# A change to a kernel

A Trainium2 kernel in Tile for eight cores. Each change is traced through the code before it is run; then its result is given, and at the end why.

## The inputs

From the reference program:

~~~python
kernel_name = 'mk_seq_preln_d1_jaxref_r8_412ad1'
_drawn_inputs = setup_float32
def setup_float32(seed: int=0):
    np.random.seed(seed)
    _w = jnp.asarray
    def _L0_attn_setup():
        import jax, jax.numpy as jnp
        import numpy as np
        HIDDEN = 256
        N_HEADS = 16
        HEAD_DIM = HIDDEN // N_HEADS
        def rotate_half(x):
            x1, x2 = jnp.split(x, 2, axis=-1)
            return jnp.concatenate([-x2, x1], axis=-1)
        key = jax.random.key(0)
        k0, k1, k2, k3, k4 = jax.random.split(key, 5)
        B, S = (1, 256)
        scale = 1.0 / np.sqrt(HIDDEN)
        return {'hidden_states': jax.random.normal(k0, (B, S, HIDDEN), dtype=jnp.float32), 'Wq': jax.random.normal(k1, (HIDDEN, HIDDEN), dtype=jnp.float32) * scale, 'Wk': jax.random.normal(k2, (HIDDEN, HIDDEN), dtype=jnp.float32) * scale, 'Wv': jax.random.normal(k3, (HIDDEN, HIDDEN), dtype=jnp.float32) * scale, 'Wo': jax.random.normal(k4, (HIDDEN, HIDDEN), dtype=jnp.float32) * scale, 'gate': jnp.zeros((1, N_HEADS, 1, 1), dtype=jnp.float32)}
    _L0_attn_in = _L0_attn_setup()
    def _L0_ffn_setup():
        import jax, jax.numpy as jnp
        import numpy as np
        B, S, H, F, E, K = (2, 128, 256, 688, 8, 2)
        key = jax.random.key(0)
        k0, k1, k2, k3, k4 = jax.random.split(key, 5)
        x = jax.random.normal(k0, (B, S, H), dtype=jnp.float32)
        router_w = jax.random.normal(k1, (E, H), dtype=jnp.float32) * 0.02
        gate_w = jax.random.normal(k2, (E, F, H), dtype=jnp.float32) * 0.02
        up_w = jax.random.normal(k3, (E, F, H), dtype=jnp.float32) * 0.02
        down_w = jax.random.normal(k4, (E, H, F), dtype=jnp.float32) * 0.02
        return {'x': x, 'router_w': router_w, 'gate_w': gate_w, 'up_w': up_w, 'down_w': down_w}
    _L0_ffn_in = _L0_ffn_setup()
    _d = {'L0_attn_hidden_states': _L0_attn_in['hidden_states'], 'L0_attn_Wq': _L0_attn_in['Wq'], 'L0_attn_Wk': _L0_attn_in['Wk'], 'L0_attn_Wv': _L0_attn_in['Wv'], 'L0_attn_Wo': _L0_attn_in['Wo'], 'L0_attn_gate': _L0_attn_in['gate'], 'L0_ffn_router_w': _L0_ffn_in['router_w'], 'L0_ffn_gate_w': _L0_ffn_in['gate_w'], 'L0_ffn_up_w': _L0_ffn_in['up_w'], 'L0_ffn_down_w': _L0_ffn_in['down_w']}
    _x0 = _d['L0_attn_hidden_states']
    _d['L0_attn_hidden_states'] = jax.random.normal(jax.random.fold_in(jax.random.key(0), 1), (1, 1024, 256), dtype=_x0.dtype)
    del _x0
    return _d
def setup_float32(seed=0):
    import zlib
    import numpy as np
    out = dict(_drawn_inputs(seed))
    spreads = {'L0_attn_gate': (0.0, 0.8)}
    factors = {'L0_ffn_router_w': 3.276,
     'L0_ffn_gate_w': 2.879,
     'L0_ffn_up_w': 2.855,
     'L0_ffn_down_w': 2.86}
    for name, (base, spread) in spreads.items():
        noise = np.random.default_rng([zlib.crc32(name.encode()), seed]).standard_normal(out[name].shape)
        drawn = base * np.exp(spread * noise) if base else spread * noise
        out[name] = jnp.asarray(drawn.astype(out[name].dtype))
    for name, factor in factors.items():
        out[name] = (out[name] * factor).astype(out[name].dtype)
    return out
def setup_inputs():
    return {k: jnp.asarray(v).astype(jnp.bfloat16) for k, v in setup_float32(0).items()}
~~~

## The kernel

This version passes the check below. Parts that the changes do not touch are left out, as marked.

~~~python
import ml_dtypes
import numpy as np
import concourse.bass as bass
import concourse.tile as tile
from concourse import mybir
F32 = mybir.dt.float32
BF = mybir.dt.bfloat16
ALU = mybir.AluOpType
AF = mybir.ActivationFunctionType
CORES = ("core_a", "core_b", "hbm")
GROUPS = [list(range(8))]
S, H, NH, HD, E, FF = 1024, 256, 16, 16, 8, 688
T = 128
NCH = 6
CH = [128] * 5 + [48]
CAP = 64
GU = 112
BOUND = 4.0 * 78.0
def input_shard_spec():
    return {
        "L0_attn_hidden_states": (None, CORES, None),
        "L0_ffn_gate_w": (CORES, None, None),
        "L0_ffn_up_w": (CORES, None, None),
        "L0_ffn_down_w": (CORES, None, None),
    }
def _rope_table():
    inv = (1.0 / np.float32(10000.0) ** (np.arange(0, H, 2, dtype=np.float32) / np.float32(H))).astype(np.float32)
    t = np.arange(S, dtype=np.float32)
    fr = (t[:, None] * inv[None, :]).astype(np.float32).astype(np.float64)
    c, s = np.cos(fr).T, np.sin(fr).T
    tab = np.stack([c, -s, s], axis=1)
    tab = tab.reshape(128, 3, 8, T).transpose(2, 0, 1, 3)
    return np.ascontiguousarray(tab).astype(ml_dtypes.bfloat16)
def _const_table():
    p = np.arange(128)
    ident = np.eye(128)
    mask8 = (p[:, None] // HD == np.arange(8)[None, :]).astype(np.float64)
    mask4 = ((p[:, None] // HD) % 4 == np.arange(4)[None, :]).astype(np.float64)
    tri = (p[:, None] < p[None, :]).astype(np.float64) - 256.0 * np.eye(128)
    iota = np.broadcast_to(np.arange(CAP) - 256.0, (128, CAP))
    return np.concatenate([ident, mask8, np.zeros((128, 8)), mask8, mask4, np.zeros((128, 4)), tri, iota], axis=1).astype(ml_dtypes.bfloat16)
def kernel(tc: tile.TileContext, ins: dict, outs: list) -> None:
# ... lines 43 to 47 left out
    with tc.sbuf_pool(name="sb", bufs=1) as sp, tc.sbuf_pool(name="wk", bufs=2) as wk, tc.psum_pool(name="ps", bufs=1) as pp:
        def mtile(name, shape=(128, 512), dt=F32):
            return pp.tile(list(shape), dt, tag="m", bufs=4, name=name)
        gw, uw, dw = ins["L0_ffn_gate_w"], ins["L0_ffn_up_w"], ins["L0_ffn_down_w"]
        wn = {n: sp.tile([128, 2, H], BF, name=f"wn_{n}") for n in "qkvo"}
        xt = sp.tile([128, H], BF, name="xt")
        cst = sp.tile([128, 288 + CAP], BF, name="cst")
        slot = cst[:, 160 : 288 + CAP]
        rope = sp.tile([128, 3, T], BF, name="rope")
        gate = sp.tile([128, NH], BF, name="gate")
        gn = sp.tile([128, NCH, H], BF, name="gn")
        un = sp.tile([128, NCH, H], BF, name="un")
        dn = sp.tile([128, 2, FF], BF, name="dn")
        rw_n = sp.tile([8, H], BF, name="rw_n")
        def wload(eng, n):
            eng.dma_start(out=wn[n][:], in_=ins[f"L0_attn_W{n}"].rearrange("(a p) h -> p a h", p=128))
        zz = sp.tile([128, 512], BF, name="zz")
        nc.vector.memset(zz[:], 0.0)
        nc.vector.memset(gn[32:64, 5], 0.0)
        nc.scalar.dma_start(out=cst[:], in_=cst_d[:])
        nc.sync.dma_start(out=xt[:], in_=x_d[0])
        wload(nc.sync, "k")
        wload(nc.scalar, "q")
        wload(nc.scalar, "v")
        nc.scalar.dma_start(out=gate[:], in_=ins["L0_attn_gate"].rearrange("a h b c -> a (h b c)").to_broadcast([128, NH]))
        pid = nc.sync.partition_id()
        nc.sync.dma_start(out=rope[:], in_=rope_d[bass.ds(pid, 1)].rearrange("a p c t -> (a p) c t"))
        for t_, d_ in ((gn, gw), (un, uw)):
            nc.sync.dma_start(out=t_[0:48, 5], in_=d_[0, 640:688])
        nc.sync.dma_start(out=dn[:], in_=dw[0].rearrange("(a p) f -> p a f", p=128))
        for t_, d_ in ((gn, gw), (un, uw)):
            nc.sync.dma_start(out=t_[:, 0:2], in_=d_[0, 0:256].rearrange("(c p) h -> p c h", p=128))
        nc.sync.dma_start(out=gn[:, 2:5], in_=gw[0, 256:640].rearrange("(c p) h -> p c h", p=128))
        def late_loads():
            for t_ in (un[:, 2, 0:1], wn["o"][:, 0, 0:1], rw_n[:, 0:1]):
                nc.vector.memset(t_, 0.0)
            nc.sync.dma_start(out=un[:, 2:5], in_=uw[0, 256:640].rearrange("(c p) h -> p c h", p=128))
            wload(nc.sync, "o")
            nc.sync.dma_start(out=rw_n[:], in_=ins["L0_ffn_router_w"][:, :])
        ident = cst[:, 0:128]
        mask8 = cst[:, 128:136]
        mask = sp.tile([128, 4, T], BF, name="mask")
        tab = sp.tile([128, 4], F32, name="tab")
        nc.vector.memset(tab[:, 0:2], 0.0)
        nc.vector.memset(tab[:, 2:3], -0.5)
        nc.scalar.activation(out=tab[:, 1:2], in_=tab[:, 0:1], func=AF.Exp)
        va = sp.tile([128, NH, 17], BF, name="va")
        nc.vector.memset(va[:, :, 16:17], 1.0)
        last_piece = sp.tile([128, 2 * GU + H], BF, name="last_piece")
        nc.vector.memset(last_piece[:], 0.0)
        kt_all = [sp.tile([128, 8, T], BF, name=f"kt_all{j}") for j in range(2)]
        va_all = sp.tile([128, 8, NH * 17], BF, name="va_all")
        mb_all = sp.tile([128, 8, 36], BF, name="mb_all")
        pw = [4 * CH[c] + H for c in range(NCH - 1)] + [2 * GU + H]
        w_all = [sp.tile([128, 8, pw[c]], BF, name=f"w_all{c}") for c in range(NCH)]
        o_buf = sp.tile([128, 8, H + 4], BF, name="o_all")
        o_all = [(o_buf[lo:hi], lo, hi) for lo, hi in ((0, 48), (48, 96), (96, 128))]
        shared = [t[:] for t in kt_all + [va_all, mb_all] + w_all] + [o_ for o_, _, _ in o_all]
        def stats(src, tag, between=None):
            st = wk.tile([128, 6], F32, name=f"st{tag}")
            mv = wk.tile([128, 2], F32, name=f"mv{tag}")
            ve = wk.tile([128, 1], F32, name=f"ve{tag}")
            r = sp.tile([128, 1], F32, name=f"r{tag}")
            nc.vector.bn_stats(out=st[:], in_=src)
            nc.vector.bn_aggr(out=mv[:], in_=st[:])
            nc.vector.tensor_scalar(out=ve[:], in0=mv[:, 1:2], scalar1=1e-5, scalar2=None, op0=ALU.add)
            nc.gpsimd.tensor_tensor(out=r[:], in0=ve[:], in1=tab[:, 2:3], op=ALU.pow)
            return mv, r
        with tc.collective(replica_groups=GROUPS, shared_outs=shared, sems=13) as cc:
            sem_i = [0]
            def gather(dst, src):
                s = cc.sems[sem_i[0]]
                sem_i[0] += 1
                inc = cc.remote_dma_broadcast_einops(dst[:], src, remote_sem=s, repeat="R p f -> S p R f")
                cc.wait_inc(s, inc, acquire=[dst[:]])
            order = tc.manual_schedule(engines={mybir.EngineType.PE, mybir.EngineType.Activation, mybir.EngineType.DVE, mybir.EngineType.Pool})
            order.__enter__()
            xn = sp.tile([128, H], BF, name="xn")
            wbox = [mtile("wps")[:, 0:512]]
            def warm(n, cols=512):
                for _ in range(n):
                    nc.tensor.matmul(wbox[0][:, 0:cols], lhsT=zz[:, 0:128], rhs=zz[:, 0:cols], start=True, stop=True)
            mv1, r1 = stats(xt[:], "a")
            nc.vector.tensor_copy(mask[:], cst[:, 152:156].unsqueeze(2).to_broadcast([128, 4, T]))
# ... lines 132 to 134 left out
            def wtrans(n, eng):
                ps = mtile(f"wt_{n}", (128, 1024), BF)
                for a in range(2):
                    for k in range(2):
                        nc.tensor.transpose(ps[:, k * 256 + a * 128 : k * 256 + a * 128 + 128], wn[n][:, a, k * 128 : (k + 1) * 128], ident)
                t = sp.tile([128, 2, H], BF, name=f"wT_{n}")
                nc.scalar.copy(t[:].rearrange("p k o -> p (k o)"), ps[:, 0:512])
                wT[n] = t
            wtrans("k", nc.scalar)
            wtrans("q", nc.scalar)
            gc = sp.tile([128, NH], F32, name="gc")
            ge = sp.tile([128, NH], F32, name="ge")
# ... lines 147 to 151 left out
            xT = sp.tile([128, 2, T], BF, name="xT")
            nc.vector.tensor_copy(xT[:].rearrange("p k t -> p (k t)"), xp[:, 0:256])
            wtrans("v", nc.scalar)
            def proj(n):
                ps = mtile(f"pr_{n}")
                for j in range(2):
                    for k in range(2):
                        nc.tensor.matmul(ps[:, j * 128 : (j + 1) * 128], lhsT=wT[n][:, k, j * 128 : (j + 1) * 128], rhs=xT[:, k, :], start=(k == 0), stop=(k == 1))
                return ps[:, 0:256].rearrange("p (j t) -> p j t", j=2)
            rot = {n: sp.tile([128, 2, T], BF, name=f"rot{n}") for n in "kq"}
            def rotary(ps, n, j, fill=()):
                t1 = wk.tile([128, T], BF, name=f"rt1{n}")
                t2 = wk.tile([128, T], BF, name=f"rt2{n}")
                nc.vector.tensor_tensor(out=t1[:], in0=ps[:, j], in1=rope[:, 0], op=ALU.mult)
                nc.vector.tensor_tensor(out=t2[:], in0=ps[:, 1 - j], in1=rope[:, 1 + j], op=ALU.mult)
                if fill:
                    fill.pop(0)()
                nc.vector.tensor_tensor(out=rot[n][:, j], in0=t1[:], in1=t2[:], op=ALU.add)
                if fill:
                    fill.pop(0)()
            qd = [sp.tile([128, 4, T], BF, name=f"qd{j}") for j in range(2)]
            def qmask(j):
                nc.vector.tensor_tensor(out=qd[j][:], in0=rot["q"][:, j : j + 1].to_broadcast([128, 4, T]), in1=mask[:], op=ALU.mult)
            kT, qT = rot["k"], rot["q"]
            def elu_pre(src, n):
                m = wk.tile([128, 2, T], BF, name=f"em{n}")
                f = wk.tile([128, 2, T], BF, name=f"ef{n}")
                nc.vector.tensor_scalar(out=m[:], in0=src[:], scalar1=0.0, scalar2=None, op0=ALU.min)
                nc.vector.tensor_scalar(out=f[:], in0=src[:], scalar1=0.0, scalar2=None, op0=ALU.max)
                return m, f
            def elu_exp(m, n):
                ex = wk.tile([128, 2, T], BF, name=f"ee{n}")
                nc.scalar.activation(out=ex[:], in_=m[:], func=AF.Exp)
                return ex
            def elu_add(f, ex, n):
                o = sp.tile([128, 2, T], BF, name=f"elu{n}")
                nc.vector.tensor_tensor(out=o[:], in0=f[:], in1=ex[:], op=ALU.add)
                return o
            kps = proj("k")
            qps = proj("q")
            vps = mtile("vps")
            for k in range(2):
                nc.tensor.matmul(vps[:, 0:256], lhsT=xT[:, k, :], rhs=wT["v"][:, k, :], start=(k == 0), stop=(k == 1))
            rotary(kps, "k", 0)
            gather(kt_all[0], kT[:, 0])
            late_loads()
            qsb = sp.tile([128, 2, T], BF, name="qsb")
            nc.scalar.copy(qsb[:].rearrange("p j t -> p (j t)"), qps.rearrange("p j t -> p (j t)"))
            nc.scalar.copy(va[:, :, 0:16], vps[:, 0:256].rearrange("p (h d) -> p h d", h=NH))
            gather(va_all, va[:].rearrange("p h d -> p (h d)"))
            ksb = sp.tile([128, 2, T], BF, name="ksb")
            nc.scalar.copy(ksb[:].rearrange("p j t -> p (j t)"), kps.rearrange("p j t -> p (j t)"))
            def piece_ops(c, act=False):
                f = CH[c]
                box = {}
                def first():
                    box["ps"] = mtile(f"wp{c}", (128, 1024), BF)
                def tr(i, k):
                    if not box:
                        first()
                    t_ = (gn, un)[i]
                    if f == 128:
                        lo = (2 * i + k) * f
                        r = f
                    else:
                        lo = k * GU + 64 * i
                        r = (64, f)[i]
                    nc.tensor.transpose(box["ps"][:, lo : lo + r], t_[0:r, c, k * 128 : (k + 1) * 128], ident[0:r, 0:r])
                def trd(a):
                    lo = pw[c] - H + a * 128
                    nc.tensor.transpose(box["ps"][0:f, lo : lo + 128], dn[:, a, c * 128 : c * 128 + f], ident)
                def fin():
                    ps = box["ps"]
                    t = sp.tile([128, pw[c]], BF, name=f"wpc{c}") if f == 128 else last_piece
                    eng = nc.scalar.copy if act else nc.vector.tensor_copy
                    if f == 128:
                        eng(t[:], ps[:, 0 : pw[c]])
                    else:
                        eng(t[:, 0 : 2 * GU], ps[:, 0 : 2 * GU])
                        eng(t[0:f, 2 * GU :], ps[0:f, 2 * GU : 2 * GU + H])
                    wpc[c] = t
                ops = [(lambda i=i, k=k: tr(i, k)) for i in range(2) for k in range(2)] + [lambda: trd(0), lambda: trd(1), fin]
                return ops
            wpc = {}
            def send(c):
                return lambda: gather(w_all[c], wpc[c][:])
            def attend_s(n):
                r, j = n % 8, n // 8
                sc = pp.tile([128, 1024], F32, tag="sc", bufs=2, name="sc")
                for a in range(2):
                    nc.tensor.matmul(sc[:, a * 512 : (a + 1) * 512], lhsT=kt_all[j][a * 64 : a * 64 + 64, r, :], rhs=qd[j][a * 64 : a * 64 + 64].rearrange("p i t -> p (i t)"), start=True, stop=True)
                return sc
            def attend_pv(n, p):
                r, j = n % 8, n // 8
                for i in range(8):
                    h = 8 * j + i
                    nc.tensor.matmul(pv[:, h * 17 : (h + 1) * 17], lhsT=p[:, i, :], rhs=va_all[:, r, h * 17 : (h + 1) * 17], start=(n == 0 and i == 0), stop=(r == 7), skip_group_check=True)
            def lin_a():
                kfp = mtile("kfp", (128, 1024), BF)
                for j in range(2):
                    nc.tensor.transpose(kfp[:, j * 128 : (j + 1) * 128], feats["k"][:, j], ident)
                nc.vector.tensor_copy(kft[:], kfp[:, 0:256])
            def lin_b():
# ... lines 255 to 257 left out
                mbt = wk.tile([128, 2, 8, 17], F32, name="mbt", bufs=1)
# ... lines 259 to 267 left out
            def lin_b2():
                norms(mtile("knp"), ksq, mbc[0:16, 34:35])
                gather(mb_all, mbc[:])
            def lin_c():
                ms = wk.tile([128, 2, 17], F32, name="ms", bufs=1)
                nc.vector.tensor_reduce(out=ms[:].rearrange("p j d -> p (j d)"), in_=mb_all[:, :, 0:34].rearrange("p r f -> p f r"), op=ALU.add, axis=mybir.AxisListType.X)
                for j in range(2):
                    nc.vector.tensor_tensor(out=mbx[:, j], in0=ms[:, j : j + 1].to_broadcast([128, 8, 17]), in1=mask8.unsqueeze(2).to_broadcast([128, 8, 17]), op=ALU.mult)
            def lin_d():
                mo = mtile("mo")
                for j in range(2):
                    nc.tensor.matmul(mo[:, j * 136 : (j + 1) * 136], lhsT=feats["q"][:, j], rhs=mbx[:, j].rearrange("p h d -> p (h d)"), start=True, stop=True)
                norms(mo, qsq, qn[:])
                mo3 = mo[:, 0:272].rearrange("p (h d) -> p h d", h=NH)
                rm = wk.tile([128, NH], F32, name="rm", bufs=1)
                ra = wk.tile([128, NH], F32, name="ra", bufs=1)
                nc.vector.reciprocal(rm[:].unsqueeze(2), mo3[:, :, 16:17])
                nc.vector.tensor_tensor(out=ra[:], in0=rm[:], in1=gs[:], op=ALU.mult)
                nc.vector.tensor_tensor(out=am[:], in0=mo3[:, :, 0:16], in1=ra[:].unsqueeze(2).to_broadcast([128, NH, 16]), op=ALU.mult)
            def lin_e():
                ps = mtile("ctm", (128, 1024), BF)
                for j in range(2):
                    nc.tensor.transpose(ps[:, j * 128 : (j + 1) * 128], am[:].rearrange("p h d -> p (h d)")[:, j * 128 : (j + 1) * 128], ident)
                nc.vector.tensor_copy(cTm[:].rearrange("p j t -> p (j t)"), ps[:, 0:256])
            def k_sq():
                nc.gpsimd.tensor_tensor(out=ksq[:], in0=kT[:], in1=kT[:], op=ALU.mult)
            def q_sq():
                nc.gpsimd.tensor_tensor(out=qsq[:], in0=qT[:], in1=qT[:], op=ALU.mult)
            def norms(ps, sq, out):
                for j in range(2):
                    nc.tensor.matmul(ps[0:16, 272:400], lhsT=cst[:, 128 + 8 * j : 144 + 8 * j], rhs=sq[:, j], start=(j == 0), stop=(j == 1))
                nc.vector.tensor_reduce(out=out, in_=ps[0:16, 272:400], op=ALU.max, axis=mybir.AxisListType.X)
            def bound():
                nc.vector.tensor_reduce(out=gk[:], in_=mb_all[0:16, :, 34:35].rearrange("p r j -> p j r"), op=ALU.max, axis=mybir.AxisListType.X)
                nc.vector.tensor_tensor(out=kq[:], in0=gk[:], in1=qn[:], op=ALU.mult)
                nc.vector.tensor_scalar(out=over[:], in0=kq[:], scalar1=BOUND * BOUND, scalar2=None, op0=ALU.is_gt)
            def x1_rows(t, part=range(3)):
                for i in part:
                    if i == 0:
                        nc.tensor.matmul(t, lhsT=ident, rhs=xt[:], start=True, stop=False)
                    else:
                        nc.tensor.matmul(t, lhsT=cTm[:, i - 1], rhs=wT["o"][:, i - 1, :], start=False, stop=False)
            def x1_first():
                late["x1"] = mtile("x10")[:, 0:256]
                x1_rows(late["x1"], [0])
            def lin_f():
                late["x1s"] = pp.tile([128, 1024], F32, tag="sc", bufs=2, name="xs")[:, 0:256]
                late["x1T"] = mtile("x1T")[:, 0:256]
                for k in range(2):
                    hs = slice(k * 128, (k + 1) * 128)
                    nc.tensor.matmul(late["x1T"][:, hs], lhsT=xt[:, hs], rhs=ident, start=(k == 0), stop=False, skip_group_check=True)
                    for j in range(2):
                        nc.tensor.matmul(late["x1T"][:, hs], lhsT=wT["o"][:, j, hs], rhs=cTm[:, j], start=False, stop=False, skip_group_check=True)
            def gate_math():
                ogm = wk.tile([128, 2, 8], F32, name="ogm", bufs=1)
                return [
                    lambda: nc.vector.tensor_scalar(out=gp[:], in0=ge[:], scalar1=1.0, scalar2=None, op0=ALU.add),
                    lambda: nc.vector.reciprocal(gs[:], gp[:]),
                    lambda: nc.vector.tensor_tensor(out=og[:], in0=ge[:], in1=gs[:], op=ALU.mult),
                    lambda: nc.vector.tensor_tensor(out=ogm[:], in0=og[:].rearrange("p (j h) -> p j h", j=2), in1=mask8.unsqueeze(1).to_broadcast([128, 2, 8]), op=ALU.mult),
                    lambda: nc.vector.tensor_reduce(out=ogf[:], in_=ogm[:], op=ALU.add, axis=mybir.AxisListType.X),
                ]
            def comb_a(j):
                pv3 = pv[:, 0:272].rearrange("p (h d) -> p h d", h=NH)[:, 8 * j : 8 * j + 8]
                rp = wk.tile([128, 8], F32, name="rp")
                nc.vector.reciprocal(rp[:].unsqueeze(2), pv3[:, :, 16:17])
                nc.vector.tensor_tensor(out=ap_[j][:], in0=pv3[:, :, 0:16], in1=rp[:].unsqueeze(2).to_broadcast([128, 8, 16]), op=ALU.mult)
            def comb_b(j):
                ps = mtile("ctp", (128, 1024), BF)
                nc.tensor.transpose(ps[:, 0:128], ap_[j][:].rearrange("p h d -> p (h d)"), ident)
                nc.vector.tensor_copy(cTp[j][:], ps[:, 0:128])
            def comb_c(j):
                for k in range(2):
                    hs = slice(k * 128, (k + 1) * 128)
                    nc.tensor.matmul(late["x1T"][:, hs], lhsT=wog[:, j, hs], rhs=cTp[j][:], start=False, stop=(j == 1), skip_group_check=True)
                for d in ("x1s", "x1"):
                    nc.tensor.matmul(late[d], lhsT=cTp[j][:], rhs=wog[:, j, :], start=False, stop=(j == 1))
            gp = sp.tile([128, NH], F32, name="gp")
            gs = sp.tile([128, NH], F32, name="gs")
            og = sp.tile([128, NH], F32, name="og")
            ogf = sp.tile([128, 2], F32, name="ogf")
            mbc = sp.tile([128, 36], BF, name="mbc")
            nc.vector.memset(mbc[:, 34:36], 0.0)
            ksq = sp.tile([128, 2, T], BF, name="ksq")
            qsq = sp.tile([128, 2, T], BF, name="qsq")
            qn = sp.tile([16, 1], F32, name="qn")
            gk = sp.tile([16, 1], F32, name="gk")
            kq = sp.tile([16, 1], F32, name="kq")
            over = sp.tile([16, 1], BF, name="over")
            kft = sp.tile([128, 256], BF, name="kft")
            mbx = sp.tile([128, 2, 8, 17], BF, name="mbx")
            am = sp.tile([128, NH, 16], BF, name="am")
            cTm = sp.tile([128, 2, T], BF, name="cTm")
            ap_ = [sp.tile([128, 8, 16], BF, name=f"ap{j}") for j in range(2)]
            cTp = [sp.tile([128, T], BF, name=f"cTp{j}") for j in range(2)]
            wog = sp.tile([128, 2, H], BF, name="wog")
            late = {}
            feats = {}
            rwc = sp.tile([8, H], BF, name="rwc")
            def center():
                sm = wk.tile([8, 2], F32, name="smrw", bufs=1)
                nc.vector.tensor_reduce(out=sm[:, 0:1], in_=rw_n[:], op=ALU.add, axis=mybir.AxisListType.X)
                nc.gpsimd.tensor_scalar(out=sm[:, 1:2], in0=sm[:, 0:1], scalar1=1.0 / H, scalar2=None, op0=ALU.mult)
                nc.gpsimd.tensor_scalar(out=rwc[:], in0=rw_n[:], scalar1=sm[:, 1:2], scalar2=None, op0=ALU.subtract)
            def wo_ops():
                box = {}
                def tr(a, k):
                    if not box:
                        box["ps"] = mtile("wt_o", (128, 1024), BF)
                    nc.tensor.transpose(box["ps"][:, k * 256 + a * 128 : k * 256 + a * 128 + 128], wn["o"][:, a, k * 128 : (k + 1) * 128], ident)
                def rt():
                    for k in range(2):
                        nc.tensor.transpose(box["ps"][:, 512 + k * 8 : 512 + (k + 1) * 8], rwc[:, k * 128 : (k + 1) * 128], ident[0:8, 0:8])
                    t = sp.tile([128, 528], BF, name="wT_o")
                    nc.vector.tensor_copy(t[:], box["ps"][:, 0:528])
                    wT["o"] = t[:, 0:512].rearrange("p (k o) -> p k o", k=2)
                    wT["r"] = t[:, 512:528].rearrange("p (k e) -> p k e", k=2)
                    for j in range(2):
                        nc.vector.tensor_scalar(out=wog[:, j], in0=wT["o"][:, j], scalar1=ogf[:, j : j + 1], scalar2=None, op0=ALU.mult)
                return [(lambda a=a, k=k: tr(a, k)) for a in range(2) for k in range(2)] + [rt]
            p0, p1, p2, p3, p4 = (piece_ops(c) for c in range(NCH - 1))
            gate_ops = gate_math()
            warm(3)
            for op in piece_ops(NCH - 1, True):
                op()
            rotary(qsb, "q", 0)
            qmask(0)
            rotary(ksb, "k", 1, gate_ops)
            gather(kt_all[1], kT[:, 1])
            send(NCH - 1)()
            k_sq()
            km, kfl = elu_pre(kT, "k")
            ke = elu_exp(km, "k")
            for op in gate_ops:
                op()
            warm(2)
            scs = {0: attend_s(0), 1: attend_s(1)}
            pv = mtile("pv")
            for op in p0 + p1[:6]:
                op()
            feats["k"] = elu_add(kfl, ke, "k")
            def q_second():
                rotary(qsb, "q", 1)
                qmask(1)
            def q_feat():
                late["qm"] = elu_pre(qT, "q")
            wo = wo_ops()
            plan = [
                [p1[6], lin_a],
# ... lines 417 to 422 left out
                [lin_c] + wo[:2],
                [lambda: comb_a(0)] + wo[2:5],
                [lin_d, lambda: comb_b(0)],
                p4[:3],
                p4[3:] + [send(4)],
                [lin_e, bound],
                [x1_first, lambda: x1_rows(late["x1"], [1, 2])],
                [lin_f],
                [lambda: x1_rows(late["x1s"]), lambda: comb_c(0)],
            ]
            for n in range(16):
                p = wk.tile([128, 8, T], BF, name="p", bufs=3)
                nc.scalar.activation(out=p[:].rearrange("p h t -> p (h t)"), in_=scs.pop(n)[:], func=AF.Exp, scale=0.25)
                if n == 7:
                    late["qe"] = elu_exp(late["qm"][0], "q")
                    feats["q"] = elu_add(late["qm"][1], late["qe"], "q")
                if n + 2 < 16:
                    scs[n + 2] = attend_s(n + 2)
                attend_pv(n, p)
                for op in plan[n]:
                    op()
            nc.scalar.activation(out=tab[:, 1:2], in_=tab[:, 0:1], func=AF.Silu)
            wbox[0] = pp.tile([128, 1024], F32, tag="sc", bufs=2, name="wps2")[:, 0:512]
            comb_a(1)
# ... lines 447 to 450 left out
            x1T = sp.tile([128, 2, T], BF, name="x1T")
            nc.scalar.copy(x1T[:].rearrange("p k t -> p (k t)"), late["x1T"])
            st2 = wk.tile([128, 6], F32, name="st2")
            mv2 = wk.tile([128, 2], F32, name="mv2")
            ve2 = wk.tile([128, 1], F32, name="ve2")
            r2 = sp.tile([128, 1], F32, name="r2")
            nc.vector.bn_stats(out=st2[:], in_=late["x1s"])
            x1b = sp.tile([128, H], BF, name="x1b")
            nc.scalar.copy(x1b[:], late["x1"])
            acc = sp.tile([128, H], F32, name="acc")
            nc.scalar.copy(acc[:], late["x1"])
# ... lines 462 to 466 left out
            mx = wk.tile([128, 8], F32, name="mx")
# ... lines 468 to 470 left out
            sel = sp.tile([128, 8], BF, name="sel")
# ... lines 472 to 474 left out
            lgs = sp.tile([128, 8], F32, name="lgs")
            nc.vector.tensor_copy(lgs[:], lg[:, 0:8])
            xn2 = sp.tile([128, H], BF, name="xn2")
# ... lines 478 to 481 left out
            oh = sp.tile([128, E, CAP], BF, name="oh")
            xg_ps = [[mtile(f"xg_ps{k}")[:, 0:256] for k in range(2)], [pp.tile([128, 1024], F32, tag="sc", bufs=2, name=f"xg_ps{k}")[:, 0:256] for k in range(2, 4)]]
            xg = [sp.tile([128, 2, 4, CAP], BF, name=f"xg{hf}") for hf in range(2)]
# ... lines 485 to 496 left out
            x1r = sp.tile([128, H], BF, name="x1r")
            nc.gpsimd.tensor_tensor(out=x1r[:], in0=acc[:], in1=x1b[:], op=ALU.subtract)
            def weights():
                nbr = wk.tile([128, 1], F32, name="nbr")
                nb = wk.tile([128, 1], F32, name="nb")
                nc.vector.tensor_scalar(out=nb[:], in0=mx[:, 0:1], scalar1=mx[:, 1:2], scalar2=-0.5, op0=ALU.add, op1=ALU.mult)
                nc.vector.tensor_tensor(out=nbr[:], in0=nb[:], in1=r2[:], op=ALU.mult)
                th = wk.tile([128, 8], F32, name="th")
                nc.scalar.activation(out=th[:], in_=lgs[:], func=AF.Tanh, bias=nbr[:], scale=r2[:])
                t5 = wk.tile([128, 8], F32, name="t5")
                nc.vector.tensor_scalar(out=t5[:], in0=th[:], scalar1=0.5, scalar2=0.5, op0=ALU.mult, op1=ALU.add)
                nc.vector.tensor_tensor(out=cw[:], in0=sel[:], in1=t5[:], op=ALU.mult)
            cnt = wk.tile([1, 9], F32, name="cnt", bufs=1)
            nc.vector.tensor_copy(cnt[:], lg[0:1, 8:17])
            def flags():
                cm = wk.tile([1, 1], F32, name="cm", bufs=1)
                f1 = wk.tile([1, 1], F32, name="f1", bufs=1)
                f2 = wk.tile([1, 1], F32, name="f2", bufs=1)
                nc.vector.tensor_reduce(out=cm[:], in_=cnt[:, 0:8], op=ALU.max, axis=mybir.AxisListType.X)
                nc.vector.tensor_scalar(out=f1[:], in0=cm[:], scalar1=CAP + 0.5, scalar2=None, op0=ALU.is_gt)
                nc.vector.tensor_scalar(out=f2[:], in0=cnt[:, 8:9], scalar1=0.5, scalar2=None, op0=ALU.is_gt)
                nc.vector.tensor_tensor(out=flag[:], in0=f1[:], in1=f2[:], op=ALU.max)
            flag = sp.tile([1, 1], mybir.dt.int32, name="flag")
            def weights_oh():
                nc.vector.tensor_tensor(out=ohc[:], in0=oh[:], in1=cw[:].unsqueeze(2).to_broadcast([128, E, CAP]), op=ALU.mult)
            def weights_T():
                ps = lgT[:]
                for i in range(4):
                    nc.tensor.transpose(ps[:, i * 128 : (i + 1) * 128], ohc[:, 2 * i : 2 * i + 2].rearrange("p e s -> p (e s)"), ident)
                nc.scalar.copy(ohT[:].rearrange("p i t -> p (i t)"), ps[:, 0:512])
            cw = sp.tile([128, 8], F32, name="cw")
            ohc = sp.tile([128, E, CAP], BF, name="ohc")
            ohT = sp.tile([128, 4, T], BF, name="ohT")
            y = [pp.tile([128, 4, H], F32, tag="sc", bufs=2, name=f"y{i}") for i in range(2)]
            hh = {}
            def gate_up(c):
                f = CH[c]
                g = mtile("g")
                u = mtile("u")
                for hf in range(2):
                    for k in range(2):
                        for i, t_ in enumerate((g, u)):
                            for e in range(4 * hf, 4 * hf + 4):
                                nc.tensor.matmul(t_[0:f, e * CAP : (e + 1) * CAP], lhsT=w_all[c][:, e, (2 * i + k) * f : (2 * i + k + 1) * f], rhs=xg[hf][:, k, e % 4, :], start=(k == 0 and e == 0), stop=(k == 1), skip_group_check=True)
                sg = wk.tile([128, 512], BF, name="sg", bufs=3)
                nc.scalar.activation(out=sg[0:f], in_=g[0:f], func=AF.Silu)
                hh[c] = wk.tile([128, E, CAP], BF, name="hh", bufs=3)
                nc.vector.tensor_tensor(out=hh[c][0:f].rearrange("p e t -> p (e t)"), in0=sg[0:f], in1=u[0:f], op=ALU.mult)
            def down(c, es=range(E)):
                f = CH[c]
                for e in es:
                    lo = (e % 2) * CAP
                    nc.tensor.matmul(y[e // 4][lo : lo + CAP, (e // 2) % 2], lhsT=hh[c][0:f, e, :], rhs=w_all[c][0:f, e, pw[c] - H :], start=(c == 0 and e % 4 < 2), stop=(c == NCH - 2), skip_group_check=True)
            def split_gate_up(c, groups):
                sg = wk.tile([128, 512], BF, name="sg", bufs=3)
                hh[c] = wk.tile([128, E, CAP], BF, name="hh", bufs=3)
                for es in groups:
                    gu = mtile("gu")
                    w = len(es) * CAP
                    for k in range(2):
                        for i in range(2):
                            for n, e in enumerate(es):
                                nc.tensor.matmul(gu[:, i * w + n * CAP : i * w + (n + 1) * CAP], lhsT=w_all[c][:, e, (2 * i + k) * 128 : (2 * i + k + 1) * 128], rhs=xg[e // 4][:, k, e % 4, :], start=(k == 0 and i == 0 and n == 0), stop=(k == 1), skip_group_check=True)
                    cols = slice(es[0] * CAP, es[0] * CAP + w)
                    nc.scalar.activation(out=sg[:, cols], in_=gu[:, 0:w], func=AF.Silu)
                    nc.vector.tensor_tensor(out=hh[c][:, es[0] : es[-1] + 1].rearrange("p e t -> p (e t)"), in0=sg[:, cols], in1=gu[:, w : 2 * w], op=ALU.mult)
            def small_gate_up(c):
                sg = wk.tile([128, 512], BF, name="sg", bufs=3)
                hh[c] = wk.tile([128, E, CAP], BF, name="hh", bufs=3)
                gu = mtile("gu")
                for e in range(E):
                    for k in range(2):
                        nc.tensor.matmul(gu[:, e * CAP : (e + 1) * CAP], lhsT=w_all[c][:, e, k * GU : k * GU + 128], rhs=xg[e // 4][:, k, e % 4, :], start=(k == 0), stop=(k == 1))
                nc.scalar.activation(out=sg[0:48], in_=gu[0:48], func=AF.Silu)
                nc.vector.tensor_tensor(out=hh[c][0:48].rearrange("p e t -> p (e t)"), in0=sg[0:48], in1=gu[64:GU], op=ALU.mult)
            for c in range(NCH - 2):
                if c == 0:
                    split_gate_up(0, (range(4), range(4, 8)))
                else:
                    gate_up(c)
                if c == 1:
# ... lines 578 to 583 left out
                if c == 3:
                    lgT = mtile("lgT", (128, 1024), BF)
                    weights_T()
            small_gate_up(NCH - 1)
            down(NCH - 3)
            split_gate_up(NCH - 2, (range(4), range(4, 6), range(6, 8)))
            down(NCH - 1)
            ysb = [sp.tile([128, 2, H], BF, name=f"ysb{i}") for i in range(2)]
            down(NCH - 2, range(4))
            nc.vector.tensor_copy(ysb[0][:], y[0][:, 0:2])
            down(NCH - 2, range(4, 8))
# ... lines 595 to 607 left out
            ob = sp.tile([128, H + 4], BF, name="ob")
            nc.scalar.copy(ob[:, 0 : H // 2 + 2], fin[0])
            nc.vector.tensor_copy(ob[:, H // 2 + 2 :], fin[1])
            def careful():
                aps = wk.tile([128, NH, 16], BF, name="c_ap", bufs=1)
                for h in range(NH):
                    j, a, i = h // 8, (h % 8) // 4, h % 4
                    sc = pp.tile([128, 1024], F32, tag="sc", bufs=2, name="c_sc")
                    for b in range(2):
                        nc.tensor.matmul(sc[:, b * 512 : (b + 1) * 512], lhsT=qd[j][a * 64 : a * 64 + 64, i], rhs=kt_all[j][a * 64 : a * 64 + 64, 4 * b : 4 * b + 4].rearrange("p r t -> p (r t)"), start=True, stop=True)
                    sm = wk.tile([128, 1], F32, name="c_sm")
                    nm = wk.tile([128, 1], F32, name="c_nm")
                    nc.vector.tensor_reduce(out=sm[:], in_=sc[:], op=ALU.max, axis=mybir.AxisListType.X)
                    nc.vector.tensor_scalar(out=nm[:], in0=sm[:], scalar1=-0.25, scalar2=None, op0=ALU.mult)
                    pr = wk.tile([128, 1024], BF, name="c_p")
# ... lines 623 to 626 left out
                    pts = wk.tile([128, 1024], BF, name="c_pts")
# ... lines 628 to 631 left out
                    rp = wk.tile([128, 1], F32, name="c_rp")
# ... lines 633 to 638 left out
                for j in range(2):
                    ps = mtile("c_ct", (128, 1024), BF)
                    nc.tensor.transpose(ps[:, 0:128], aps[:, 8 * j : 8 * j + 8].rearrange("p h d -> p (h d)"), ident)
                    ct = wk.tile([128, T], BF, name="c_cts")
                    nc.vector.tensor_copy(ct[:], ps[:, 0:128])
                    nc.tensor.matmul(x1s[:, 0:256], lhsT=ct[:], rhs=wog[:, j, :], start=False, stop=(j == 1))
                cacc = wk.tile([128, H], F32, name="c_acc", bufs=1)
                cob = wk.tile([128, H], BF, name="c_ob", bufs=1)
                nc.vector.tensor_copy(cacc[:], x1s[:, 0:256])
                st = wk.tile([128, 6], F32, name="c_st", bufs=1)
                mv = wk.tile([128, 2], F32, name="c_mv", bufs=1)
                ve = wk.tile([128, 1], F32, name="c_ve", bufs=1)
                rs = wk.tile([128, 1], F32, name="c_rs", bufs=1)
# ... lines 652 to 655 left out
                cx = wk.tile([128, H], BF, name="c_xn", bufs=1)
# ... lines 657 to 660 left out
                cxT = wk.tile([128, 2, T], BF, name="c_xT", bufs=1)
# ... lines 662 to 665 left out
                cls = wk.tile([128, 8], F32, name="c_lgs", bufs=1)
                cmx = wk.tile([128, 8], F32, name="c_mx", bufs=1)
                cnb = wk.tile([128, 1], F32, name="c_nb", bufs=1)
                cth = wk.tile([128, 8], F32, name="c_th", bufs=1)
                ccw = wk.tile([128, 8], F32, name="c_cw", bufs=1)
                nc.vector.tensor_copy(cls[:], cl[:, 0:8])
                nc.vector.max(out=cmx[:], in_=cls[:])
                nc.vector.tensor_scalar(out=cnb[:], in0=cmx[:, 0:1], scalar1=cmx[:, 1:2], scalar2=-0.5, op0=ALU.add, op1=ALU.mult)
                nc.scalar.activation(out=cth[:], in_=cls[:], func=AF.Tanh, bias=cnb[:])
                nc.vector.tensor_scalar(out=cth[:], in0=cth[:], scalar1=0.5, scalar2=0.5, op0=ALU.mult, op1=ALU.add)
                nc.vector.scalar_tensor_tensor(out=ccw[:], in0=cls[:], scalar=cmx[:, 1:2], in1=cth[:], op0=ALU.is_ge, op1=ALU.mult)
                for q4 in range(2):
                    cy = pp.tile([128, 4, H], F32, tag="sc", bufs=2, name="c_y")
                    for c in range(NCH):
                        f = CH[c]
                        gu = (mtile("c_g"), mtile("c_u"))
                        for i, t_ in enumerate(gu):
                            for e4 in range(4):
                                for k in range(2):
                                    lo = (2 * i + k) * f if f == 128 else k * GU + 64 * i
                                    nc.tensor.matmul(t_[0:f, e4 * 128 : (e4 + 1) * 128], lhsT=w_all[c][:, q4 * 4 + e4, lo : lo + f], rhs=cxT[:, k, :], start=(k == 0), stop=(k == 1))
                        sg = wk.tile([128, 512], BF, name="c_sg")
                        nc.scalar.activation(out=sg[0:f], in_=gu[0][0:f], func=AF.Silu)
                        ch = wk.tile([128, 4, T], BF, name="c_h")
                        nc.vector.tensor_tensor(out=ch[0:f].rearrange("p e t -> p (e t)"), in0=sg[0:f], in1=gu[1][0:f], op=ALU.mult)
                        for e4 in range(4):
                            nc.tensor.matmul(cy[:, e4], lhsT=ch[0:f, e4, :], rhs=w_all[c][0:f, q4 * 4 + e4, pw[c] - H :], start=(c == 0 and e4 % 2 == 0), stop=(c == NCH - 1), skip_group_check=True)
                    for e4 in range(4):
                        e = q4 * 4 + e4
                        nc.vector.scalar_tensor_tensor(out=(cob if e == E - 1 else cacc)[:], in0=cy[:, e4], scalar=ccw[:, e : e + 1], in1=cacc[:], op0=ALU.mult, op1=ALU.add)
                nc.gpsimd.tensor_copy(ob[:, 2 : H + 2], cob[:])
            unsafe = nc.values_load(flag[0:1, 0:1], engines=(mybir.EngineType.PE, mybir.EngineType.Activation, mybir.EngineType.DVE, mybir.EngineType.Pool), min_val=0, max_val=1)
            with tc.If(unsafe > 0):
                careful()
            order.__exit__(None, None, None)
            for o_, lo, hi in o_all:
                gather(o_, ob[lo:hi])
        ov = out_d[0].rearrange("(r p) f -> p r f", p=128)
        for o_, lo, hi in o_all:
            nc.sync.dma_start(out=ov[lo:hi], in_=o_[:, :, 2 : H + 2])
~~~

## The check

Each version is built for the chip and then run in the instruction-level simulator with its race detector on. The run must end, and the outputs must be finite and agree with the reference within bounds. A version can fail by a data race, a semaphore race, a deadlock, NaN or inf, wrong values, a read of memory that it has not written, or a refusal by the build. The simulator fills memory that was never written with NaN and refuses most reads of bytes that still belong to an earlier tile. Tile gives a tile its slot at its first write; tiles of one tag take their slots in the order in which the code first writes them, while other ready work may be reordered; a deadlock over slots is found when the kernel is built. The race detector takes semaphore waits and drains, with what follows from them, as order. Queue order serves between TensorE's matmuls and transposes, except in the row-tile case below; on another engine it does not order a compute instruction's write after an earlier compute instruction's read, whatever the distance. It also counts as data races, when nothing orders them, two engines on one PSUM bank and 32-partition quadrant, reads included; two matmuls from different row tiles of one tiling mode into one bank and quadrant; and two Pool instructions in which different Q7 cores both read or both write the same 16 partitions, the cores being counted from each operand's start partition. A wait on an engine's compute instruction covers its earlier compute instructions. Most reads of SBUF or PSUM bytes last written under another tensor's name are refused, padding included.

## Change 1, to the kernel above

~~~diff
--- before.py
+++ after.py
@@ -72,9 +72,9 @@
         nc.scalar.dma_start(out=gate[:], in_=ins["L0_attn_gate"].rearrange("a h b c -> a (h b c)").to_broadcast([128, NH]))
         pid = nc.sync.partition_id()
         nc.sync.dma_start(out=rope[:], in_=rope_d[bass.ds(pid, 1)].rearrange("a p c t -> (a p) c t"))
+        nc.sync.dma_start(out=dn[:], in_=dw[0].rearrange("(a p) f -> p a f", p=128))
         for t_, d_ in ((gn, gw), (un, uw)):
             nc.sync.dma_start(out=t_[0:48, 5], in_=d_[0, 640:688])
-        nc.sync.dma_start(out=dn[:], in_=dw[0].rearrange("(a p) f -> p a f", p=128))
         for t_, d_ in ((gn, gw), (un, uw)):
             nc.sync.dma_start(out=t_[:, 0:2], in_=d_[0, 0:256].rearrange("(c p) h -> p c h", p=128))
         nc.sync.dma_start(out=gn[:, 2:5], in_=gw[0, 256:640].rearrange("(c p) h -> p c h", p=128))
@@ -93,12 +93,10 @@
         nc.scalar.activation(out=tab[:, 1:2], in_=tab[:, 0:1], func=AF.Exp)
         va = sp.tile([128, NH, 17], BF, name="va")
         nc.vector.memset(va[:, :, 16:17], 1.0)
-        last_piece = sp.tile([128, 2 * GU + H], BF, name="last_piece")
-        nc.vector.memset(last_piece[:], 0.0)
         kt_all = [sp.tile([128, 8, T], BF, name=f"kt_all{j}") for j in range(2)]
         va_all = sp.tile([128, 8, NH * 17], BF, name="va_all")
         mb_all = sp.tile([128, 8, 36], BF, name="mb_all")
-        pw = [4 * CH[c] + H for c in range(NCH - 1)] + [2 * GU + H]
+        pw = [4 * CH[c] + H for c in range(NCH - 1)] + [2 * GU + H // 2]
         w_all = [sp.tile([128, 8, pw[c]], BF, name=f"w_all{c}") for c in range(NCH)]
         o_buf = sp.tile([128, 8, H + 4], BF, name="o_all")
         o_all = [(o_buf[lo:hi], lo, hi) for lo, hi in ((0, 48), (48, 96), (96, 128))]
@@ -173,19 +171,17 @@
             def qmask(j):
                 nc.vector.tensor_tensor(out=qd[j][:], in0=rot["q"][:, j : j + 1].to_broadcast([128, 4, T]), in1=mask[:], op=ALU.mult)
             kT, qT = rot["k"], rot["q"]
-            def elu_pre(src, n):
-                m = wk.tile([128, 2, T], BF, name=f"em{n}")
+            def elu_pos(src, n):
                 f = wk.tile([128, 2, T], BF, name=f"ef{n}")
-                nc.vector.tensor_scalar(out=m[:], in0=src[:], scalar1=0.0, scalar2=None, op0=ALU.min)
                 nc.vector.tensor_scalar(out=f[:], in0=src[:], scalar1=0.0, scalar2=None, op0=ALU.max)
-                return m, f
-            def elu_exp(m, n):
+                return f
+            def elu_exp(src, n):
                 ex = wk.tile([128, 2, T], BF, name=f"ee{n}")
-                nc.scalar.activation(out=ex[:], in_=m[:], func=AF.Exp)
+                nc.scalar.activation(out=ex[:], in_=src[:], func=AF.Exp)
                 return ex
             def elu_add(f, ex, n):
                 o = sp.tile([128, 2, T], BF, name=f"elu{n}")
-                nc.vector.tensor_tensor(out=o[:], in0=f[:], in1=ex[:], op=ALU.add)
+                nc.vector.scalar_tensor_tensor(out=o[:], in0=ex[:], scalar=1.0, in1=f[:], op0=ALU.min, op1=ALU.add)
                 return o
             kps = proj("k")
             qps = proj("q")
@@ -197,10 +193,10 @@
             late_loads()
             qsb = sp.tile([128, 2, T], BF, name="qsb")
             nc.scalar.copy(qsb[:].rearrange("p j t -> p (j t)"), qps.rearrange("p j t -> p (j t)"))
+            ksb = sp.tile([128, 2, T], BF, name="ksb")
+            nc.scalar.copy(ksb[:].rearrange("p j t -> p (j t)"), kps.rearrange("p j t -> p (j t)"))
             nc.scalar.copy(va[:, :, 0:16], vps[:, 0:256].rearrange("p (h d) -> p h d", h=NH))
             gather(va_all, va[:].rearrange("p h d -> p (h d)"))
-            ksb = sp.tile([128, 2, T], BF, name="ksb")
-            nc.scalar.copy(ksb[:].rearrange("p j t -> p (j t)"), kps.rearrange("p j t -> p (j t)"))
             def piece_ops(c, act=False):
                 f = CH[c]
                 box = {}
@@ -218,17 +214,18 @@
                         r = (64, f)[i]
                     nc.tensor.transpose(box["ps"][:, lo : lo + r], t_[0:r, c, k * 128 : (k + 1) * 128], ident[0:r, 0:r])
                 def trd(a):
-                    lo = pw[c] - H + a * 128
-                    nc.tensor.transpose(box["ps"][0:f, lo : lo + 128], dn[:, a, c * 128 : c * 128 + f], ident)
+                    if f == 128:
+                        lo = pw[c] - H + a * 128
+                        nc.tensor.transpose(box["ps"][0:f, lo : lo + 128], dn[:, a, c * 128 : c * 128 + f], ident)
+                        return
+                    if a == 0:
+                        nc.tensor.transpose(box["ps"][:, 2 * GU : pw[c]], zz[:, 0:128], ident)
+                    nc.tensor.transpose(box["ps"][64 * a : 64 * a + f, 2 * GU : pw[c]], dn[:, a, c * 128 : c * 128 + f], ident)
                 def fin():
                     ps = box["ps"]
-                    t = sp.tile([128, pw[c]], BF, name=f"wpc{c}") if f == 128 else last_piece
+                    t = sp.tile([128, pw[c]], BF, name=f"wpc{c}")
                     eng = nc.scalar.copy if act else nc.vector.tensor_copy
-                    if f == 128:
-                        eng(t[:], ps[:, 0 : pw[c]])
-                    else:
-                        eng(t[:, 0 : 2 * GU], ps[:, 0 : 2 * GU])
-                        eng(t[0:f, 2 * GU :], ps[0:f, 2 * GU : 2 * GU + H])
+                    eng(t[:], ps[:, 0 : pw[c]])
                     wpc[c] = t
                 ops = [(lambda i=i, k=k: tr(i, k)) for i in range(2) for k in range(2)] + [lambda: trd(0), lambda: trd(1), fin]
                 return ops
@@ -390,14 +387,19 @@
             warm(3)
             for op in piece_ops(NCH - 1, True):
                 op()
-            rotary(qsb, "q", 0)
+            rk = [wk.tile([128, T], BF, name=f"rk{i}") for i in range(2)]
+            fill = [
+                lambda: nc.vector.tensor_tensor(out=rk[0][:], in0=ksb[:, 1], in1=rope[:, 0], op=ALU.mult),
+                lambda: nc.vector.tensor_tensor(out=rk[1][:], in0=ksb[:, 0], in1=rope[:, 2], op=ALU.mult),
+            ]
+            rotary(qsb, "q", 0, fill)
             qmask(0)
-            rotary(ksb, "k", 1, gate_ops)
+            nc.vector.tensor_tensor(out=kT[:, 1], in0=rk[0][:], in1=rk[1][:], op=ALU.add)
             gather(kt_all[1], kT[:, 1])
             send(NCH - 1)()
             k_sq()
-            km, kfl = elu_pre(kT, "k")
-            ke = elu_exp(km, "k")
+            ke = elu_exp(kT, "k")
+            kfl = elu_pos(kT, "k")
             for op in gate_ops:
                 op()
             warm(2)
@@ -410,7 +412,7 @@
                 rotary(qsb, "q", 1)
                 qmask(1)
             def q_feat():
-                late["qm"] = elu_pre(qT, "q")
+                late["qm"] = elu_pos(qT, "q")
             wo = wo_ops()
             plan = [
                 [p1[6], lin_a],
@@ -434,8 +436,8 @@
                 p = wk.tile([128, 8, T], BF, name="p", bufs=3)
                 nc.scalar.activation(out=p[:].rearrange("p h t -> p (h t)"), in_=scs.pop(n)[:], func=AF.Exp, scale=0.25)
                 if n == 7:
-                    late["qe"] = elu_exp(late["qm"][0], "q")
-                    feats["q"] = elu_add(late["qm"][1], late["qe"], "q")
+                    late["qe"] = elu_exp(qT, "q")
+                    feats["q"] = elu_add(late["qm"], late["qe"], "q")
                 if n + 2 < 16:
                     scs[n + 2] = attend_s(n + 2)
                 attend_pv(n, p)
@@ -546,6 +548,11 @@
                 f = CH[c]
                 for e in es:
                     lo = (e % 2) * CAP
+                    if f < 128:
+                        for b in range(2):
+                            rows = slice(64 * b, 64 * b + f)
+                            nc.tensor.matmul(y[e // 4][lo : lo + CAP, (e // 2) % 2, b * 128 : (b + 1) * 128], lhsT=hh[c][rows, e, :], rhs=w_all[c][rows, e, 2 * GU :], start=False, stop=False, skip_group_check=True)
+                        continue
                     nc.tensor.matmul(y[e // 4][lo : lo + CAP, (e // 2) % 2], lhsT=hh[c][0:f, e, :], rhs=w_all[c][0:f, e, pw[c] - H :], start=(c == 0 and e % 4 < 2), stop=(c == NCH - 2), skip_group_check=True)
             def split_gate_up(c, groups):
                 sg = wk.tile([128, 512], BF, name="sg", bufs=3)
@@ -568,7 +575,8 @@
                     for k in range(2):
                         nc.tensor.matmul(gu[:, e * CAP : (e + 1) * CAP], lhsT=w_all[c][:, e, k * GU : k * GU + 128], rhs=xg[e // 4][:, k, e % 4, :], start=(k == 0), stop=(k == 1))
                 nc.scalar.activation(out=sg[0:48], in_=gu[0:48], func=AF.Silu)
-                nc.vector.tensor_tensor(out=hh[c][0:48].rearrange("p e t -> p (e t)"), in0=sg[0:48], in1=gu[64:GU], op=ALU.mult)
+                for b in range(2):
+                    nc.vector.tensor_tensor(out=hh[c][64 * b : 64 * b + 48].rearrange("p e t -> p (e t)"), in0=sg[0:48], in1=gu[64:GU], op=ALU.mult)
             for c in range(NCH - 2):
                 if c == 0:
                     split_gate_up(0, (range(4), range(4, 8)))
@@ -687,8 +695,14 @@
                         sg = wk.tile([128, 512], BF, name="c_sg")
                         nc.scalar.activation(out=sg[0:f], in_=gu[0][0:f], func=AF.Silu)
                         ch = wk.tile([128, 4, T], BF, name="c_h")
-                        nc.vector.tensor_tensor(out=ch[0:f].rearrange("p e t -> p (e t)"), in0=sg[0:f], in1=gu[1][0:f], op=ALU.mult)
+                        for b in range(1 if f == 128 else 2):
+                            nc.vector.tensor_tensor(out=ch[64 * b : 64 * b + f].rearrange("p e t -> p (e t)"), in0=sg[0:f], in1=gu[1][0:f], op=ALU.mult)
                         for e4 in range(4):
+                            if f < 128:
+                                for b in range(2):
+                                    rows = slice(64 * b, 64 * b + f)
+                                    nc.tensor.matmul(cy[:, e4, b * 128 : (b + 1) * 128], lhsT=ch[rows, e4, :], rhs=w_all[c][rows, q4 * 4 + e4, 2 * GU :], start=False, stop=True, skip_group_check=True)
+                                continue
                             nc.tensor.matmul(cy[:, e4], lhsT=ch[0:f, e4, :], rhs=w_all[c][0:f, q4 * 4 + e4, pw[c] - H :], start=(c == 0 and e4 % 2 == 0), stop=(c == NCH - 1), skip_group_check=True)
                     for e4 in range(4):
                         e = q4 * 4 + e4
~~~

### Trace

1. The hunks in order.
 - Loads: the `dn` DMA moves ahead of the two `[0:48, 5]` loads on the SP queue.
 - `last_piece` and its memset go. `pw[5]` falls from 480 to 2*112+128 = 352, so `w_all[5]` is [128, 8, 352].
 - ELU: `elu_pre` becomes `elu_pos`, `elu_exp` reads the unclipped source, and `elu_add` takes min(ex, 1) + f.
 - The `ksb` copy moves ahead of the `va` copy and its gather.
 - `trd`/`fin`: for the 48-row piece, a zero transpose and two transposes go to partitions 0:48 and 64:112, columns 224:352, with one full evacuation.
 - Rotary k is inlined as fills with tiles `rk0`, `rk1`. `gate_ops` runs wholly in its own loop.
 - `q_feat` and the n == 7 block adapt to the new ELU.
 - `down`: for f = 48, two matmuls per expert, over rows 0:48 and 64:112, each into 128 columns of `y`.
 - `small_gate_up`: `hh[5]` is written twice, at 0:48 and 64:112.
 - `careful` receives the same split into `cy`.

2. Loads. Does anything read `dn` or `gn[:, 5]` under a changed assumption? The memset of `gn[32:64, 5]` still comes first and the DMA overwrites 32:48. The tiles `dn`, `gn` and `un` are disjoint and their readers take waits on the tiles. The move changes only arrival times.

3. Space. `last_piece` was 480*2 = 960 B and `wpc5` is 704 B. `w_all[5]` falls by 8*128*2 = 2048 B. The `em` tags free 2*2*512 = 2048 B, while `rk0` and `rk1` cost 2*2*256 = 1024 B. The total falls.

4. The last piece by hand. For i=0, k=0, `lo` = 0 and r = 64, so columns 0:64 are written. For i=1, k=0, columns 64:112 are written. k=1 gives 112:176 and 176:224. All four outputs span 128 partitions. Then `trd(0)` issues `nc.tensor.transpose(box["ps"][:, 2 * GU : pw[c]], zz[:, 0:128], ident)`, filling 224:352 on 128 partitions with zeros. The `dn[:, 0, 640:688]` transpose follows onto partitions 0:48, and `trd(1)` writes 64:112.
 The range 640:688 ends exactly at FF = 688. Each output is [48, 128] from a [128, 48] input, starting at 0 or 64, which are legal column positions.
 Does zero against data form a race? All three use 128 contraction rows, hence the same row tile, and TensorE queue order serves there. PSUM writes land in issue order. Two-byte transposes overwrite and do not accumulate, and every run here is even and aligned. `fin` reads 0:352, all of it written, so no stale or NaN bytes reach `wpc[5]`.

5. Gather. `gather(w_all[c], wpc[c][:])` now sends 352 columns into a [128, 8, 352] tile, so the widths agree. There is still one gather for this piece, and the printed gathers keep their number and order for `sems=13`, because the moved `ksb` copy is not a gather.
 `small_gate_up` reads `k * GU : k * GU + 128`, at most column 240 < 352. For k=1 the columns 224:240 are down weights or zeros and land in `gu` rows 112:128. The readers take only `gu[0:48]` and `gu[64:GU]`. Closed.

6. ELU. Is min(exp(x), 1) + max(x, 0) the old value? For x > 0 the old code added exp(0) = 1 and the new one clips to 1. For x ≤ 0 the two match. An overflow to inf would need x near 88. The inputs are normalised rows times weights scaled by 1/16, giving values of order 1. Operands are SBUF tiles at partition 0 with an immediate. `late["qm"]` is now a single tile and is passed as `late["qm"]`, not indexed. `qT` is written by `q_second`, in the omitted part of the plan. `q_feat` already read `qT`; whether both plan entries precede n == 7 sits on unprinted lines.

7. Rotary. `rotary(qsb, "q", 0, fill)` pops the first fill after t2 and the second after the q add. The fills give ksb[:,1]*rope[:,0] and ksb[:,0]*rope[:,2], which are `ps[:, j]*rope[:, 0]` and `ps[:, 1-j]*rope[:, 1+j]` at j = 1. Their add to `kT[:, 1]` comes after both and before the gather. `ksb` is written earlier, in the ScalarE copy. `gate_ops` formerly lost two entries to the rotary; now all five run in order in the later loop. `kT` is complete before `elu_exp(kT, "k")`. Nothing fails here.

8. `small_gate_up`. For b = 1: out = `hh[5][64:112]`, in0 = `sg[0:48]` in SBUF, in1 = `gu[64:112]` in PSUM. Only one tensor input is in PSUM and only one in SBUF, so the quadrant hang of two SBUF inputs does not arise. Rows 48:64 of `hh[5]` stay unwritten, but `rows` takes 0:48 and 64:112 only.

9. `down(5)`. Values: block b holds output columns b*128:(b+1)*128, since `trd(a)` transposes `dn[:, a]`. The same h multiplies both, so the arithmetic is right. `start=False` is right too, as `down(0)` opened each bank and quadrant and `down(4)` closes later.

10. Order inside `down(5)`. What separates the b = 0 and b = 1 matmuls? Take e = 0: `lo` = 0 and M = CAP = 64.
 - b = 0: lhsT `hh[5][0:48, 0, :]`, K = 48 from partition 0, in the row tile at 0; out `y[0][0:64, 0, 0:128]`, bytes 0:512.
 - b = 1: lhsT `hh[5][64:112, 0, :]`, K = 48 from partition 64, in the row tile at 64; out `y[0][0:64, 0, 128:256]`, bytes 512:1024.
 Each is a 64-row by 64-column tile, so the tiling mode is one. `y` is [128, 4, 256] fp32, 4096 B or two banks. Index (e//2)%2 = 0 or 1 covers bytes 0:2048, the first bank. Both outputs are in that bank on quadrants 0 and 1.
 The Trainium skill's PSUM page says that two TensorE writes from different row tiles of one tiling mode into one bank and quadrant raise the collision error, and that software must synchronise them.

11. Could a wait stand between them? Both are consecutive on TensorE with `start=False`. The b = 1 matmul may wait for VectorE's second `hh[5]` write, but that write depends on `sg`, `gu` and not on the b = 0 matmul, so it gives no order. Queue order is the only relation left, and the check does not accept it across row tiles. The disjoint columns do not help, since the conflict is by bank and quadrant.
 The middle trip e = 3 has `lo` = 64 and index 1: bytes 1024:1536 and 1536:2048, quadrants 2 and 3, same bank. The last trip e = 7 is the same in `y[1]`. By contrast `attend_s` also uses row tiles at 0 and 64, yet writes `sc[:, a * 512 : (a + 1) * 512]`, one 2 KiB bank per tile.

12. `careful`. The `cy[:, e4, b * 128 : (b + 1) * 128]` pair repeats the pattern with M = 128, but only if `unsafe > 0`. Most of its body is unprinted and the verdict does not need it.

13. Weighing. The addresses, widths, arithmetic and operand rules traced on the printed lines hold. The matmul pair in `down(NCH - 1)` runs on every core and on every schedule, with nothing ordering its row tiles. The build has no evident reason to refuse it: starts 0 and 64 are legal and Tile leaves two TensorE instructions in queue order. The forecast is a data race reported on the PSUM bank of `y[0]`, at the first expert of the last chunk.

Verdict before the run: it fails with a data race (chance of passing: 5 in 100).

### Result

The version failed with a data race.

~~~text
concourse.bass_interp.WorkerRaceCondition: Worker process crashed during simulation: 1 (exit code 1), 2 (exit code 1), 3 (exit code 1), 4 (exit code 1), 5 (exit code 1), 6 (exit code 1), 7 (exit code 1)
Worker 1 raised bass_rust.PsumBankConflict: PSUM bank conflict (core 0): PE WRITE(y0_740) and the earlier PE WRITE(y0_740) both use PSUM bank 4, partitions 0-31, and nothing orders them: the earlier instruction is PE instruction #1012 and engine PE is only synchronized with PE instructions through #930. PSUM collision: two Tensor Engine matmuls from different row tiles (stationary operands at SBUF partitions 0 and 64, tiling mode 64x64) write the same PSUM bank quadrant (partitions 0-63 and 0-63) without ordering. The PE array runs different row tiles of one tiling mode concurrently; on trn2 t [cut]
Prior Instruction I-1016 :  PE Matmult out=[dt.float32@y0_740_set:[[1024, 64], [1, 128]]] in=[dt.bfloat16@w_all5_149_set+224:[[2816, 48], [1, 128]], dt.bfloat16@hh_944_set:[[512, 48], [1, 64]]] start_tensor_calc=False stop_tensor_calc=False tile_size=(64, 64) tile_position=(0, 0) ldweights=False  layer=timed_kernel
Current Instruction I-1017 :  PE Matmult out=[dt.float32@y0_740_set+128:[[1024, 64], [1, 128]]] in=[dt.bfloat16@w_all5_149_set+180448:[[2816, 48], [1, 128]], dt.bfloat16@hh_944_set+32768:[[512, 48], [1, 64]]] start_tensor_calc=False stop_tensor_calc=False tile_size=(64, 64) tile_position=(64, 0) ldweights=False  layer=timed_kernel
Prior Instruction Traceback:
File "kernel.py", line 598, in kernel
down(NCH - 1)
File "kernel.py", line 554, in down
nc.tensor.matmul(y[e // 4][lo : lo + CAP, (e // 2) % 2, b * 128 : (b + 1) * 128], lhsT=hh[c][rows, e, :], rhs=w_all[c][rows, e, 2 * GU :], start=False, stop=False, skip_group_check=True)
~~~

## Trying a fix

Steps 10 and 11 found it: I-1016 and I-1017 are blocks 0 and 1 of expert 0, writing `y0_740` in bank 4 from partitions 0 and 64. A repair must give both one row tile, keeping the 352-column payload; step 12's `cy` pair needs it too.

~~~diff
--- before.py
+++ after.py
@@ -94,4 +94,6 @@
         va = sp.tile([128, NH, 17], BF, name="va")
         nc.vector.memset(va[:, :, 16:17], 1.0)
+        hz = sp.tile([128, 2, 512], BF, name="hz")
+        nc.vector.memset(hz[:], 0.0)
         kt_all = [sp.tile([128, 8, T], BF, name=f"kt_all{j}") for j in range(2)]
         va_all = sp.tile([128, 8, NH * 17], BF, name="va_all")
@@ -551,6 +553,5 @@
                     if f < 128:
                         for b in range(2):
-                            rows = slice(64 * b, 64 * b + f)
-                            nc.tensor.matmul(y[e // 4][lo : lo + CAP, (e // 2) % 2, b * 128 : (b + 1) * 128], lhsT=hh[c][rows, e, :], rhs=w_all[c][rows, e, 2 * GU :], start=False, stop=False, skip_group_check=True)
+                            nc.tensor.matmul(y[e // 4][lo : lo + CAP, (e // 2) % 2, b * 128 : (b + 1) * 128], lhsT=hz[:, b, e * CAP : (e + 1) * CAP], rhs=w_all[c][:, e, 2 * GU :], start=False, stop=False, skip_group_check=True)
                         continue
                     nc.tensor.matmul(y[e // 4][lo : lo + CAP, (e // 2) % 2], lhsT=hh[c][0:f, e, :], rhs=w_all[c][0:f, e, pw[c] - H :], start=(c == 0 and e % 4 < 2), stop=(c == NCH - 2), skip_group_check=True)
@@ -570,5 +571,4 @@
             def small_gate_up(c):
                 sg = wk.tile([128, 512], BF, name="sg", bufs=3)
-                hh[c] = wk.tile([128, E, CAP], BF, name="hh", bufs=3)
                 gu = mtile("gu")
                 for e in range(E):
@@ -577,5 +577,5 @@
                 nc.scalar.activation(out=sg[0:48], in_=gu[0:48], func=AF.Silu)
                 for b in range(2):
-                    nc.vector.tensor_tensor(out=hh[c][64 * b : 64 * b + 48].rearrange("p e t -> p (e t)"), in0=sg[0:48], in1=gu[64:GU], op=ALU.mult)
+                    nc.vector.tensor_tensor(out=hz[64 * b : 64 * b + 48, b], in0=sg[0:48], in1=gu[64:GU], op=ALU.mult)
             for c in range(NCH - 2):
                 if c == 0:
@@ -695,12 +695,12 @@
                         sg = wk.tile([128, 512], BF, name="c_sg")
                         nc.scalar.activation(out=sg[0:f], in_=gu[0][0:f], func=AF.Silu)
-                        ch = wk.tile([128, 4, T], BF, name="c_h")
+                        ch = wk.tile([128, 4, T], BF, name="c_h") if f == 128 else None
                         for b in range(1 if f == 128 else 2):
-                            nc.vector.tensor_tensor(out=ch[64 * b : 64 * b + f].rearrange("p e t -> p (e t)"), in0=sg[0:f], in1=gu[1][0:f], op=ALU.mult)
+                            co = ch[:].rearrange("p e t -> p (e t)") if f == 128 else hz[64 * b : 64 * b + f, b]
+                            nc.vector.tensor_tensor(out=co, in0=sg[0:f], in1=gu[1][0:f], op=ALU.mult)
                         for e4 in range(4):
                             if f < 128:
                                 for b in range(2):
-                                    rows = slice(64 * b, 64 * b + f)
-                                    nc.tensor.matmul(cy[:, e4, b * 128 : (b + 1) * 128], lhsT=ch[rows, e4, :], rhs=w_all[c][rows, q4 * 4 + e4, 2 * GU :], start=False, stop=True, skip_group_check=True)
+                                    nc.tensor.matmul(cy[:, e4, b * 128 : (b + 1) * 128], lhsT=hz[:, b, e4 * T : (e4 + 1) * T], rhs=w_all[c][:, q4 * 4 + e4, 2 * GU :], start=False, stop=True, skip_group_check=True)
                                 continue
                             nc.tensor.matmul(cy[:, e4], lhsT=ch[0:f, e4, :], rhs=w_all[c][0:f, q4 * 4 + e4, pw[c] - H :], start=(c == 0 and e4 % 2 == 0), stop=(c == NCH - 1), skip_group_check=True)
~~~

Both blocks now contract over 128 rows from partition 0, so queue order serves. In `hz`, block b is zero outside its 48 rows, and the received weights are finite on every partition, so the other block adds zero. `hz` costs 2048 bytes per partition, less than the 3328 that change 1 frees. Its memset precedes all products. The remaining risk is a fault hidden behind the first one, in later or unprinted code. Chance of passing: 88 in 100.

The patched version passed the check.

The patch cures the fault: both blocks contract over all 128 rows in one row tile. This was shown on the simulator only, as the version was not run on a chip. One row tile was a choice and not a must, as the text before the patch has it: other banks or quadrants, or a wait between the two matmuls, would also have kept them apart. The 352-column payload stays. The patch gives up the 48-row contraction and adds a 1024-column memset, where change 1 had dropped one of 480 columns; in `careful`, `hz` is one buffer where `c_h` had two. The `careful` hunks are not proven by this run.

## Why change 1 failed

The deciding rule comes from the check's own text and from the Trainium skill's PSUM page: queue order does not serve between two matmuls of different row tiles of one tiling mode that write one bank and quadrant, and disjoint columns do not help. Before the change each expert had a single matmul over `hh[c][0:f, e, :]`, from partition 0.

A chip would be harmed: the page measured error 1004 for such writes at 4 or more fp32 columns per matmul, and these have 128.

The trace in hindsight. Steps 10 and 11 decided it, and the message bears them out. One side remark is false: step 12 says that most of the body of `careful` is unprinted, but most of it is printed and 26 of its lines are left out. The verdict did not rest on that.

Step 6 left the order of `q_second` and `q_feat` in the plan to left-out lines. The patch does not touch them, and the patched version passed, which clears this doubt in the simulator. The pair into `cy` that step 12 found was not reported; the patched version has both of its blocks in one row tile as well.

To carry over. When two matmuls run in different row tiles of one tiling mode, as with stationary operands at partitions 0 and 64, check that they write different PSUM banks or different quadrants, or that a wait or an explicit drain orders them. Disjoint columns of one bank do not separate row tiles.
